# A change to a kernel

A Trainium2 kernel in Tile. Each change is traced through the code before it is run; then its result is given, and at the end why.

## The inputs

The reference program's inputs, by name, type and shape:

~~~text
L0_attn_x: float32 [4, 512, 512]
L0_attn_W_DQ: float32 [128, 512]
L0_attn_W_UQ: float32 [2048, 128]
L0_attn_W_QR: float32 [1024, 128]
L0_attn_W_DKV: float32 [128, 512]
L0_attn_W_UK: float32 [2048, 128]
L0_attn_W_UV: float32 [2048, 128]
L0_attn_W_KR: float32 [64, 512]
L0_attn_W_O: float32 [512, 2048]
L0_ffn_W1: float32 [7, 512, 512]
L0_ffn_Wg: float32 [7, 512, 512]
L0_ffn_W2: float32 [7, 512, 512]
L0_ffn_Ws1: float32 [512, 512]
L0_ffn_Wsg: float32 [512, 512]
L0_ffn_Ws2: float32 [512, 512]
L0_ffn_gate_w: float32 [512, 7]
L0_ffn_gate_b: float32 [7]
L0_ffn_biases: float32 [7]
~~~

## The kernel

This version passes the check below. Parts that the changes do not touch are left out, as marked.

~~~python
import math
from contextlib import ExitStack, nullcontext
import concourse.bass as bass
import concourse.tile as tile
from concourse import mybir
from concourse.bass import ts
from concourse.masks import make_identity, make_upper_triangular
from concourse._compat import with_exitstack
F32 = mybir.dt.float32
BF16 = mybir.dt.bfloat16
I32 = mybir.dt.int32
AF = mybir.ActivationFunctionType
ALU = mybir.AluOpType
AX = mybir.AxisListType
PSUM = bass.MemoryType.PSUM
P = 128
B, S, D = 4, 512, 512
NT = B * S
NTT = NT // P
TPB = S // P
DC = D // P
H, DH, DHR, LAT = 16, 128, 64, 128
NPAIR = H // 2
NE, TOPK, FF = 7, 3, 512
FC = FF // P
NUNIT = (NT * TOPK + NE * (S - 1)) // S
NBLK = NUNIT * TPB
SURE = NT * TOPK // S
GE = 32
LN_EPS = 1e-5
CLIP = 80.0
QK_SCALE = 1.0 / math.sqrt(DH + DHR)
PT_W = [S - kc * P for kc in range(TPB)]
@with_exitstack
# ... lines 35 to 58 left out
):
    nc = tc.nc
    keep = tc.keep_in_program_order
    x_f = x.rearrange("b s d -> (b s) d")
    out_f = out.rearrange("b s d -> (b s) d")
    const = ctx.enter_context(tc.tile_pool(name="const", bufs=1))
    ident = const.tile([P, P], F32, tag="ident", name="ident")
    make_identity(nc, ident)
    tri = const.tile([P, P], F32, tag="tri", name="tri")
    make_upper_triangular(nc, tri, 1.0, diag=True)
    ones = const.tile([P, P], F32, tag="ones", name="ones")
    nc.gpsimd.memset(ones, 1.0)
    one_row = const.tile([P, P], F32, tag="one_row", name="one_row")
    nc.gpsimd.memset(one_row, 0.0)
    for j in range(4):
        nc.gpsimd.memset(one_row[32 * j : 32 * j + 1, :], 1.0)
    acc = const.tile([P, NTT, D], F32, tag="acc", name="acc")
    xnT = const.tile([P, DC, NT], F32, tag="xnT", name="xnT")
    dram = ctx.enter_context(tc.tile_pool(name="dram", bufs=1, space=bass.MemoryType.DRAM))
    xn_d = dram.tile([NT * 4, D // 4], F32, tag="xn_d", name="xn_d")
    y_d = dram.tile([NBLK * P, D], F32, tag="y_d", name="y_d")
    m_d = dram.tile([H // 4, 7, P, D], F32, tag="m_d", name="m_d")
    pos_i = const.tile([P, NTT, TOPK], I32, tag="pos_i", name="pos_i")
    wk = const.tile([P, NTT, TOPK], F32, tag="wk", name="wk")
    idx_i = const.tile([P, 4, NBLK], I32, tag="idx_i", name="idx_i")
    es_i = const.tile([P, NUNIT], I32, tag="es_i", name="es_i")
    used_i = const.tile([P, 1], I32, tag="used_i", name="used_i")
    moe = ctx.enter_context(ExitStack())
    wb = moe.enter_context(tc.tile_pool(name="wb", bufs=1, side="right"))
    sw = moe.enter_context(tc.tile_pool(name="sw", bufs=1, side="right"))
    fps = moe.enter_context(tc.tile_pool(name="fps", bufs=2, space=PSUM))
    wbuf = [wb.tile([P, DC, D], F32, tag=f"w{i}", name=f"w{i}") for i in range(3)]
    wsum = [
        [wb.tile([P, 2, D // 2], F32, tag=f"f{i}_{k}", name=f"f{i}_{k}") for k in range(3)]
        for i in range(3)
    ]
    half = [slice(0, S // 2), slice(S // 2, S)]
    def rows(src):
        return src.rearrange("(c p) f -> p c f", p=P)
    def ffn_in(at, name, w, x_of, between):
        hp = fps.tile([P, S], F32, tag="h", name=f"h_{name}")
        gp = fps.tile([P, S], F32, tag="g", name=f"g_{name}")
        for ps, wt in ((hp, w[0]), (gp, w[1])):
            for f in range(FC):
                for c in range(DC):
                    keep(
                        nc.tensor.matmul(
                            ps[:, ts(f, P)],
                            wt[:, c, ts(f, P)],
                            x_of(c),
# ... lines 109 to 114 left out
        sl = sw.tile([P, S], F32, tag="v", name=f"sl_{name}", bufs=5)
# ... lines 116 to 119 left out
    def ffn_out(name, at_t, w, fix=lambda ins: None):
        yp = fps.tile([P, D], F32, tag="y", name=f"y_{name}")
        for f in range(FC):
            fix(
                nc.tensor.matmul(
                    yp, at_t[:, f, :], w[2][:, f, :], start=(f == 0), stop=(f == FC - 1)
                )
            )
        return yp
    def behind(eng):
        there = reversed(nc.cur_bb.bb.instructions)
        prev = next((i for i in there if i.engine == eng.engine), None)
        return tc.issue_after(prev) if prev is not None else nullcontext()
    def gather(blk, q):
        s, t = divmod(blk, TPB)
        if q == 0:
            xs[blk] = sw.tile([P, 4, P], F32, tag="xs", name=f"xs_{blk}", bufs=4)
        with behind(nc.gpsimd):
            nc.gpsimd.indirect_dma_start(
                out=xs[blk][:, q, :],
                out_offset=None,
                in_=xn_d[:, :],
                in_offset=bass.IndirectOffsetOnAxis(ap=idx_i[:, q, blk : blk + 1], axis=0),
                bounds_check=NT * 4 - 1,
            )
    xs, xT = {}, {}
    def turn(blk):
        s, t = divmod(blk, TPB)
        if t == 0:
            xT[s] = sw.tile([P, DC, S], F32, tag="x", name=f"xT_{s}") if s <= SURE else xT[SURE]
        to = xT[s][:, :, ts(t, P)].rearrange("p c (q i) -> p q c i", q=4)
        keep(nc.vector.transpose(to, xs.pop(blk).rearrange("p q (c j) -> p q c j", c=DC)))
    ORDER = (0, 1, 5, 4, 6, 2, 3)
    BANK = (0, 1, 2, 0, 2, 0, 0)
    def first_factors(add, sub, a11, a12, a21, a22, s1, s2, s4, s3):
        add(s1, a21, a22)
        sub(s2, s1, a11)
        sub(s4, a12, s2)
        sub(s3, a11, a21)
        return a11, a12, s4, a22, s1, s2, s3
    def second_factors(sub, b11, b12, b21, b22, t1, t2, t4, t3):
        sub(t1, b12, b11)
        sub(t2, b22, t1)
        sub(t4, b21, t2)
        sub(t3, b22, b12)
        return b11, b21, b22, t4, t1, t2, t3
    def seven(a, b, banks, then, fix=lambda ins: None):
        used = set()
        for p in ORDER:
# ... lines 169 to 183 left out
    last = [None]
    def load_in(dst, src):
        with tc.issue_after(last[0]) if last[0] is not None else nullcontext():
            last[0] = nc.sync.dma_start(dst, src).ins
    def load_unit(s, i, n):
        with tc.issue_after(last[0]) if last[0] is not None else nullcontext():
            e = nc.sync.value_load(es_i[0:1, s : s + 1], min_val=0, max_val=NE - 1)
            mine = (w1, wg, w2)[i][bass.ds(e, 1), :, :].rearrange("o d f -> (o d) f")
            last[0] = nc.sync.dma_start(wbuf[i][:, :, half[n]], rows(mine)[:, :, half[n]]).ins
    def turn4(dst, src, halves=False):
        for q in range(4):
            for r in range(4):
                to = dst[ts(r, 32), :, ts(q, 32)]
                if halves:
                    to = dst[ts(r, 32), :, ts(q // 2, 64)]
                    to = to.rearrange("f c (r i) -> f c i r", r=2)[:, :, ts(q % 2, 16), :]
                yield lambda to=to, q=q, r=r: keep(
                    nc.vector.transpose(to, src[ts(q, 32), :, ts(r, 32)])
                )
    V, G = nc.vector, nc.gpsimd
    def block(t):
        if len(t.shape) > 2:
            axes = " ".join("abc"[: len(t.shape) - 1])
            t = t.rearrange(f"p {axes} -> p ({axes})")
        return t.rearrange("p (j f) -> p j f", j=2)
    def blocks(t):
        return [[t[:, 2 * k : 2 * k + 2, half[n]] for n in range(2)] for k in range(2)]
    def banks_of(tag, name):
        ps = []
        for k, t in enumerate((tag, tag, "tp")):
            ps.append(block(fps.tile([P, S], F32, tag=t, name=f"{name}_{k}")))
        return ps
    def product(name, tag, a, w, done, hooks):
        banks = banks_of(tag, name)
        def kept(i, k):
            t = sw.tile([P, D], F32, tag="v", name=f"v{i}_{name}", bufs=5)
            keep(nc.scalar.copy(block(t), banks[k]))
            return block(t)
        copies = {0: (1, 0), 5: (2, 0), 4: (5, 2), 6: (3, 0)}
        sums = {1: 1, 2: 2, 3: 0}
        def then(p):
            if p in copies:
                done(copies[p][0], kept(*copies[p]))
            else:
                done(-p, banks[sums[p]])
            if p in hooks:
                hooks[p]()
        seven(a, w, banks, then, keep)
    def product_h(name, at, a, w, hooks={}, fix=lambda ins: None, more=G):
        (c11, c12), (c21, c22) = blocks(at)
        v = {}
        def silu(*blocks):
            for c in blocks:
                keep(nc.scalar.activation(c, c, AF.Silu))
        def done(i, src):
            v[i] = src
            if i == -1:
                fix(V.tensor_add(c11, src, v[1]))
            elif i == 3:
                silu(c11)
                fix(more.tensor_add(c22, v[3], v[5]))
            elif i == -2:
                fix(V.tensor_add(c12, src, v[2]))
            elif i == -3:
                silu(c12, c22)
                keep(nc.scalar.activation(c21, src, AF.Silu))
        product(f"h{name}", "h", a, w, done, hooks)
    def product_g(name, at, a, w, hooks={}, fix=lambda ins: None, more=G):
# ... lines 252 to 267 left out
        x = [block(sw.tile([P, S], F32, tag=f"as{i}", name=f"as{i}_{name}")) for i in (1, 2, 4)]
# ... lines 269 to 273 left out
    def act_tile(name):
        return sw.tile([P, FC, S], F32, tag="at", name=f"at_{name}")
    def feature_factors(i, add, sub):
        (a11, a21), (a12, a22) = blocks(wbuf[i])
        return first_factors(add, sub, a11, a12, a21, a22, *wsum[i], a21)
    def weight_factors(sub):
        (b11, b12), (b21, b22) = blocks(wbuf[2])
        return second_factors(sub, b11, b12, b21, b22, *wsum[2], b12)
    GATHER = (*range(10), *range(15, 21))
    fac, todo = {}, []
    rows_of, x_sums = {}, []
    def later(eng):
        def add(*t):
            todo.append(lambda: keep(eng.tensor_add(*t)))
        def sub(*t):
            todo.append(lambda: keep(eng.tensor_sub(*t)))
        return add, sub
    def do(n):
        for op in todo[:n]:
            op()
        del todo[:n]
    def unit_work(s, k, hi):
# ... lines 296 to 310 left out
        if n < hi:
# ... lines 312 to 319 left out
            if k in (18, 19, 20):
                if k == 18:
                    (b11, b12), (b21, b22) = blocks(xT[n])
                    if n <= SURE:
                        x_sums[:] = [
                            sw.tile([P, S], F32, tag=f"xt{i}", name=f"xt{i}_r{n}") for i in range(3)
# ... lines 326 to 331 left out
    def unit_hooks(s, stage, hi, work):
        def hook(i):
            return lambda: work(s, 7 * stage + i, hi)
        return {p: hook(i) for i, p in enumerate(ORDER)}
    with tc.tile_pool(name="rt", bufs=1) as rt, tc.tile_pool(name="fwork", bufs=2) as fw:
        gw = rt.tile([P, DC, GE], F32, tag="gw", name="gw")
        gb = rt.tile([P, NE], F32, tag="gb", name="gb")
        eb = rt.tile([P, NE], F32, tag="eb", name="eb")
        def load_x(g):
            keep(nc.sync.dma_start(acc[:, g, :], x_f[ts(g, P), :]))
        def center(mv, rs, t):
            return mv[:, t, 0:1], rs[:, t : t + 1], ALU.subtract, ALU.mult
        def norm(g0, n):
            return scaled(g0, n, *statistics(g0, n))
        def statistics(g0, n):
            mv = fw.tile([P, n, 2], F32, tag=f"mv{n}", name=f"mv_{g0}")
            for t in range(n):
                st = fw.tile([P, 6], F32, tag="st", name=f"st_{g0}_{t}")
                keep(nc.vector.bn_stats(st, acc[:, g0 + t, :]))
                keep(nc.vector.bn_aggr(mv[:, t, :], st))
            ve = fw.tile([P, n], F32, tag=f"ve{n}", name=f"ve_{g0}")
            keep(nc.vector.tensor_scalar_add(ve, mv[:, :, 1], LN_EPS))
            sd = fw.tile([P, n], F32, tag=f"sd{n}", name=f"sd_{g0}")
            keep(nc.scalar.activation(sd, ve, AF.Sqrt))
            return mv, ve, sd
        def scaled(g0, n, mv, ve, sd):
            r0 = fw.tile([P, n], F32, tag=f"r0{n}", name=f"r0_{g0}")
            keep(nc.vector.reciprocal(r0, sd))
            nt = fw.tile([P, n], F32, tag=f"nt{n}", name=f"nt_{g0}")
# ... lines 361 to 363 left out
            rs = fw.tile([P, n], F32, tag=f"rs{n}", name=f"rs_{g0}")
            keep(nc.vector.tensor_mul(rs, r0, nt))
            out = []
            for t in range(n):
                g = g0 + t
                if n == 1 or t % 2 == 0:
                    xp = fw.tile([P, 4, DC, 32], F32, tag="xp", name=f"xp_{g}")
                else:
                    xp = sw.tile([P, DC, P], F32, tag="xs", name=f"xp_{g}", bufs=4)
                    xp = xp.rearrange("p a (c j) -> p a c j", c=DC)
                if n == 1:
                    xn = sw.tile([P, D], F32, tag=("as1", "as2", "as4", "xt0")[g], name=f"xn_{g}")
# ... lines 376 to 386 left out
            xq = sw.tile([P, DC, S], F32, tag=tag, name=f"xq_{g0}")
# ... lines 388 to 393 left out
        def turn_batch(b, xq):
            for t in range(TPB):
                to = xnT[:, :, ts(b * TPB + t, P)].rearrange("p c (q i) -> p q c i", q=4)
                src = xq[:, ts(t, 4), :].rearrange("p q (c j) -> p q c j", c=DC)
                keep(nc.vector.transpose(to, src))
        def turn_x(g, xn):
            tp = fps.tile([P, DC, P], F32, tag="tp", name=f"xt_{g}")
            for c in range(DC):
                keep(nc.tensor.transpose(tp[:, c, :], xn[:, ts(c, P)], ident))
            keep(nc.scalar.copy(xnT[:, :, ts(g, P)], tp))
        def expert_of_unit(first, left, unit):
            per = [P, NUNIT, NE]
            cmp = rt.tile(per, F32, tag="cmp", name="cmp")
            es = rt.tile([P, 2, NUNIT], F32, tag="es", name="es")
# ... lines 408 to 415 left out
            full = rt.tile([P, NUNIT], F32, tag="full", name="full")
# ... lines 417 to 430 left out
            any_ = rt.tile([P, 2, NE], F32, tag="any", name="any")
            nc.vector.tensor_scalar(any_[:, 0, :], left, float(P), None, ALU.is_gt)
            nc.vector.tensor_scalar(any_[:, 1, :], left, 0.0, None, ALU.is_gt)
            n_any = rt.tile([P, 2], F32, tag="n_any", name="n_any")
            nc.vector.tensor_reduce(n_any, any_, AX.X, ALU.add)
            nc.vector.tensor_scalar(n_any[:, 1:2], n_any[:, 1:2], -1.0, None, ALU.add)
            most = rt.tile([P, 1], F32, tag="most", name="most")
# ... lines 438 to 440 left out
        def routing():
            lgT_ps = fps.tile([P, S], F32, tag="tp", name="lgT_ps")
# ... lines 443 to 453 left out
            lgT = rt.tile([P, S], F32, tag="lgT", name="lgT")
            nc.vector.tensor_copy(lgT, lgT_ps)
            yield
            lg = fps.tile([P, TPB, P], F32, tag="tp", name="lg")
# ... lines 458 to 460 left out
            def t3(tag, dt=F32):
                return rt.tile(full, dt, tag=tag, name=tag)
            def t2(tag):
                return rt.tile([P, NTT], F32, tag=tag, name=tag)
            def over_e(a):
                return a[:, :, None].to_broadcast(full)
            def over_g(a):
                return a[:, None, :].to_broadcast(full)
# ... lines 469 to 486 left out
            before = rt.tile([P, NTT, NE, NE], F32, tag="before", name="before")
# ... lines 488 to 515 left out
            all_b = rt.tile([P, NE], BF16, tag="all_b", name="all_b")
            nc.vector.tensor_copy(all_b, src[:, NTT - 1, :])
            yield
            ps = fps.tile([P, NTT, NE], F32, tag="tp", name="pos_ps")
            keep(nc.tensor.matmul(ps, below_b, sel_b, start=True, stop=False))
            keep(nc.tensor.matmul(ps, ones_b, exc_b, start=False, stop=True))
            tot = fps.tile([P, NE], F32, tag="g", name="tot_ps")
            keep(nc.tensor.matmul(tot, ones_b, all_b, start=True, stop=True))
            tot_s = rt.tile([P, NE], F32, tag="tot_s", name="tot_s")
            nc.vector.tensor_copy(tot_s, tot)
            big = rt.tile([P, NE, B], F32, tag="big", name="big")
# ... lines 527 to 532 left out
            ns = rt.tile([P, NE], F32, tag="ns", name="ns")
            nc.vector.tensor_reduce(ns, big, AX.X, ALU.add)
            first = rt.tile([P, NE + 1], F32, tag="first", name="first")
# ... lines 536 to 538 left out
            left = rt.tile([P, NE], F32, tag="left", name="left")
            nc.vector.scalar_tensor_tensor(left, ns, -float(S), tot_s, ALU.mult, ALU.add)
            key = rt.tile([P, NE], F32, tag="key", name="key")
            nc.vector.scalar_tensor_tensor(key, left, 8.0, blk_n[:, :NE], ALU.mult, ALU.subtract)
            more = rt.tile([P, NE, NE], F32, tag="more", name="more")
# ... lines 544 to 549 left out
            unit = rt.tile([P, NE], F32, tag="unit", name="unit")
            nc.vector.tensor_reduce(unit, more, AX.X, ALU.add)
            nc.vector.tensor_scalar(unit, unit, first[:, NE : NE + 1], None, ALU.add)
            off = rt.tile([P, 3, NE], F32, tag="off", name="off")
# ... lines 554 to 570 left out
            posk = rt.tile([P, NTT, TOPK], F32, tag="posk", name="posk")
# ... lines 572 to 581 left out
            ri = rt.tile(pick, I32, tag="ri", name="ri")
            si = rt.tile(pick, I32, tag="si", name="si")
            nc.vector.tensor_scalar(ri, pos_i, P - 1, None, ALU.bitwise_and)
            nc.vector.tensor_scalar(si, pos_i, 7, None, ALU.logical_shift_right)
            rf = rt.tile(pick, F32, tag="rf", name="rf")
            sf = rt.tile(pick, F32, tag="sf", name="sf")
# ... lines 588 to 590 left out
            for q in range(4):
                gs = slice(q * TPB, (q + 1) * TPB)
                oh = [P, TPB, TOPK, P]
                ohr = fw.tile(oh, BF16, tag="ohr", name=f"ohr_{q}", bufs=1)
# ... lines 595 to 601 left out
                ohs = fw.tile([P, TPB, TOPK, 2, NBLK], BF16, tag="ohs", name=f"ohs_{q}", bufs=1)
                eq = fw.tile(os_, F32, tag="eq", name=f"eq_{q}", bufs=1)
# ... lines 604 to 617 left out
                if tok is None:
                    tok = fps.tile([P, 2, NBLK], F32, tag="tp", name="tok_ps")
# ... lines 620 to 630 left out
            tg = rt.tile([P, NBLK], F32, tag="tg", name="tg")
# ... lines 632 to 637 left out
            tq = fps.tile([P, 4, NBLK], F32, tag="tp", name="tq")
# ... lines 639 to 643 left out
        def shared_in(g, between):
            at = fw.tile([P, FC, P], F32, tag="at1", name=f"at_s{g}")
            return ffn_in(at, f"s{g}", shared, lambda c: xnT[:, c, ts(g, P)], between)
        def shared_out(g, at, fix=lambda ins: None):
            yp = ffn_out(f"s{g}", at, shared, fix)
            fix(nc.vector.tensor_add(acc[:, g, :], yp, acc[:, g, :]))
        def tokens(b):
            (b11, b12), (b21, b22) = blocks(xnT[:, :, ts(b, S)])
            x, ops = [], []
            def place(i):
                t = sw if i < 3 else fw
                x.append(block(t.tile([P, S], F32, tag=f"xt{i}", name=f"xt{i}_{b}", bufs=1)))
                return x[-1]
            def sub(*t):
                keep(V.tensor_sub(*t))
# ... lines 659 to 668 left out
        def parts_of(b):
            it = tokens(b)
            return lambda: next(it)
        def product_y(b, a, w, hooks={}, fix=lambda ins: None):
            def c(t, n):
                g = b * TPB + 2 * t
                return acc[:, g : g + 2, half[n]]
            to = {1: c(0, 0), -1: c(0, 0), 2: c(0, 1), -2: c(0, 1)}
            to.update({5: c(1, 1), 3: c(1, 1), -3: c(1, 0)})
            def done(i, src):
                eng = G if i > 0 else V
                fix(eng.tensor_add(to[i], src, to[i]))
            product(f"ys{b}", "y", a, w, done, hooks)
        def load(dst, src):
            keep(nc.sync.dma_start(dst, src))
        load_x(0)
# ... lines 685 to 692 left out
        warm = fps.tile([P, TPB, P], F32, tag="y", name="warm")
        for i in range(13):
            keep(nc.tensor.matmul(warm[:, i % TPB, :], ident, ident, start=True, stop=True))
        below_b = rt.tile([P, P], BF16, tag="below_b", name="below_b")
        make_upper_triangular(nc, below_b, 1.0, diag=False)
        ones_b = rt.tile([P, P], BF16, tag="ones_b", name="ones_b")
        nc.gpsimd.memset(ones_b, 1.0)
        row_n = rt.tile([P, P], F32, tag="row_n", name="row_n")
        blk_n = rt.tile([P, NBLK], F32, tag="blk_n", name="blk_n")
        by512 = rt.tile([P, B], F32, tag="by512", name="by512")
        part_n = rt.tile([P, 1], F32, tag="part_n", name="part_n")
        for t, n, step, mul in (
            (row_n, P, 1, 0), (blk_n, NBLK, 1, 0), (by512, B, S, 0), (part_n, 1, 1, 1)
        ):
# ... lines 707 to 710 left out
        quarter_i = rt.tile([P, 1], I32, tag="quarter_i", name="quarter_i")
        quarter_n = rt.tile([P, 1], F32, tag="quarter_n", name="quarter_n")
        row_of = rt.tile([P, 4, 4, 32], F32, tag="row_of", name="row_of")
# ... lines 714 to 717 left out
        none = rt.tile([P, P], F32, tag="none", name="none")
        nc.gpsimd.memset(none, 0.0)
        nc.gpsimd.memset(gw, 0.0)
        tiles = {0: norm(0, 1)}
        turn_x(0, tiles[0])
        tiles[1] = norm(1, 1)
        def between_0():
            tiles[2] = norm(2, 1)
            turn_x(1, tiles[1])
            tiles[3] = norm(3, 1)
            for g in range(2 * TPB, NTT):
                load_x(g)
            load(gw[:, :, :NE], gate_w.rearrange("(c p) e -> p c e", p=P))
            load(gb, gate_b[None, :].to_broadcast([P, NE]))
            load(eb, biases[None, :].to_broadcast([P, NE]))
        def between():
            if t + 1 < TPB:
                turn_x(t + 1, tiles[t + 1])
                xq[t] = norm(t * TPB, TPB)
            else:
                stats[3] = statistics(3 * TPB, TPB)
                turn_batch(1, xq.pop(1))
        stats = {}
        at, xq = None, {}
# ... lines 742 to 747 left out
        def route():
            next(parts)
        def gadd(*t):
            return G.tensor_add(*t)
        def gsub(*t):
            return G.tensor_sub(*t)
# ... lines 754 to 771 left out
        def route_and_sums():
            route()
            x_of()
# ... lines 775 to 777 left out
        at_2 = fw.tile([P, FC, S], F32, tag="at2", name="at_s2", bufs=1)
# ... lines 779 to 789 left out
        def gathers(n):
            for t, q in wanted[:n]:
                gather(t, q)
            del wanted[:n]
        def first_gathers():
            route()
            gathers(2)
        one, two = (lambda n=n: gathers(n) for n in (1, 2))
# ... lines 798 to 807 left out
    aw = ctx.enter_context(tc.tile_pool(name="aw", bufs=1))
    dqT = aw.tile([P, DC, LAT], F32, tag="dqT", name="dqT")
    dkvT = aw.tile([P, DC, LAT], F32, tag="dkvT", name="dkvT")
    krT = aw.tile([P, DC, P], F32, tag="krT", name="krT")
    qrT = aw.tile([P, NPAIR, P], F32, tag="qrT", name="qrT")
    a_h = aw.tile([P, H, LAT], F32, tag="a_h", name="a_h")
    stage = ExitStack()
    sg = stage.enter_context(tc.tile_pool(name="stage", bufs=1))
    def unit_out(s, a, w, hooks):
        def to(t, n):
            at = (s * TPB + 2 * t) * P
            return y_d[at : at + 2 * P, half[n]].rearrange("(j p) f -> p j f", p=P)
        v = {}
        def done(i, src):
# ... lines 822 to 831 left out
            elif i == -3:
                t = block(sw.tile([P, D], F32, tag="v", name=f"v4_r{s}", bufs=5))
# ... lines 834 to 836 left out
    def quarters(name, n=4):
        t = sg.tile([P, DC, n, 32], F32, tag="in", name=f"in_{name}", bufs=2)
        return t, [t[ts(a, 32)] for a in range(4)]
    def nothing():
        pass
    def turn_quarters(dst, t):
        to = dst.rearrange("p c (q i) -> p (c q) i", q=4)
        turned = lambda: keep(nc.vector.transpose(to, t.rearrange("p c q j -> p (c q) j")))
        return [nothing] * 15 + [turned]
    def turn_halves(dst, t):
        steps, n = [], t.shape[2]
        for q in range(4):
            to = dst[:, :, ts(q // 2, 64)].rearrange("f c (r i) -> f c i r", r=2)
            to = to[:, :, ts(q % 2, 16), :]
            steps.append(lambda to=to, q=q: keep(nc.vector.transpose(to, t[:, :, q % n, :])))
        return [nothing] * 12 + steps
    def piece_down(name, src, dst):
        def load():
            n = src.shape[0] // 32
            t, parts = quarters(name, n)
            of = src.rearrange("(q i) (c f) -> i c q f", i=32, c=DC)
            for a, part in enumerate(parts):
                load_in(part, of[:, :, :, ts(a, 32)])
            return t
        def first(t):
            return (turn_quarters if src.shape[0] == P else turn_halves)(dst, t)
        return load, first, None
    def piece_qr(q):
        def load():
            t, parts = quarters(f"qr{q}")
            for a, part in enumerate(parts):
                src = w_qr[q * 4 * P : (q + 1) * 4 * P, ts(a, 32)]
                load_in(
                    part.rearrange("i c q j -> i (c q) j"),
                    src.rearrange("(n i) j -> i n j", i=32),
                )
            return t
        def first(t):
            return turn_halves(qrT[:, ts(q, 4), :], t)
        return load, first, None
    def four(src, q):
        return src[q * 4 * DH : (q + 1) * 4 * DH, :].rearrange("(h p) l -> p h l", p=P)
    def piece_a(q):
        def load():
            t = [sg.tile([P, 4, LAT], F32, tag=f"a{i}", name=f"in_a{q}_{i}") for i in range(2)]
            for i, src in enumerate((w_uq, w_uk)):
                load_in(t[i], four(src, q))
            return t
        def second(t):
            ap = fps.tile([P, 4, LAT], F32, tag="tp", name=f"ap_{q}")
            for k in range(4):
                keep(
                    nc.tensor.matmul(
                        ap[:, k, :], t[0][:, k, :], t[1][:, k, :], start=True, stop=True
                    )
                )
            keep(nc.scalar.copy(a_h[:, ts(q, 4), :], ap))
        return load, None, second
    uv, woT = {}, {}
    def piece_m(h):
        def load():
            if h % 4 == 0:
                uv[h // 4] = sg.tile([P, 4, LAT], F32, tag="uv", name=f"uv_{h // 4}", bufs=2)
                load_in(uv[h // 4], four(w_uv, h // 4))
            t, parts = quarters(f"m{h}")
            for a, part in enumerate(parts):
                src = w_o[:, h * DH + 32 * a : h * DH + 32 * a + 32]
                load_in(
                    part.rearrange("i c q j -> i (c q) j"),
                    src.rearrange("(n i) j -> i n j", i=32),
                )
            return t
        def first(t):
            woT[h] = sg.tile([P, DC, P], F32, tag="woT", name=f"woT_{h}", bufs=2)
            return turn_quarters(woT[h], t)
        def second(t):
            mp = fps.tile([P, D], F32, tag="y", name=f"mp_{h}")
            wo = woT.pop(h).rearrange("p c d -> p (c d)")
            keep(nc.tensor.matmul(mp, uv[h // 4][:, h % 4, :], wo, start=True, stop=True))
            if h % 2 == 0:
                mg[h // 2] = sg.tile([P, 2, D], F32, tag="mg", name=f"mg_{h // 2}", bufs=3)
            keep(nc.scalar.copy(mg[h // 2][:, h % 2, :], mp))
            if h % 4 == 3:
                assert not w_steps
                factors(h // 4, mg.pop(h // 2 - 1), mg.pop(h // 2))
        return load, first, second
    mg = {}
    def factors(q, m0, m1):
        (b11, b12), (b21, b22) = ([m[:, :, half[n]] for n in range(2)] for m in (m0, m1))
        t = [sg.tile([P, 2, D // 2], F32, tag=f"t{k}", name=f"t{k}_{q}") for k in range(3)]
        def sub(*t):
            w_steps.append(lambda: keep(V.tensor_sub(*t)))
        of = second_factors(sub, b11, b12, b21, b22, *t, b12)
        def store():
            for p, f in enumerate(of):
                with behind(nc.gpsimd):
                    nc.gpsimd.dma_start(m_d[q, p].rearrange("l (j f) -> l j f", j=2), f)
        w_steps.append(store)
# ... lines 935 to 941 left out
    STEPS = 9
    loads, firsts, seconds = {}, {}, {}
    done = 0
    for k, (_, first, second) in enumerate(pieces):
# ... lines 946 to 954 left out
    loaded, steps = {}, []
    def lat(b, i):
        return xnT[:, i, ts(b, S)]
    def project(b, psum):
        if b % 2 == 0:
            two = psum(f"pj_kr_{b}")
            for c in range(DC):
                for j in range(2):
                    r = slice(j * DHR, (j + 1) * DHR)
                    keep(
                        nc.tensor.matmul(
                            two[r, :],
                            krT[:, c, r],
                            xnT[:, c, ts(b + j, S)],
                            start=(c == 0),
                            stop=(c == DC - 1),
                        )
                    )
            raw = hw.tile([P, S], F32, tag="raw", name=f"kraw_{b}")
            keep(nc.scalar.copy(raw, two))
            turned[b] = hw.tile([P, S], F32, tag="kr", name=f"kr_{b}", bufs=1)
            rope(turned[b], raw, f"k{b}")
        ps = []
        for wT, name in ((dqT, "cq"), (dkvT, "ckv")):
            p = psum(f"pj_{name}_{b}")
            for c in range(DC):
                keep(
                    nc.tensor.matmul(
                        p, wT[:, c, :], xnT[:, c, ts(b, S)], start=(c == 0), stop=(c == DC - 1)
                    )
                )
            ps.append(p)
        keep(nc.scalar.copy(lat(b, 0), ps[0]))
        keep(nc.vector.tensor_copy(lat(b, 1), ps[1]))
        src = turned[b - b % 2][(b % 2) * DHR : (b % 2 + 1) * DHR, :]
        for j in range(2):
            keep(nc.vector.tensor_copy(lat(b, 2)[j * DHR : (j + 1) * DHR, :], src))
    turned = {}
    def turn_keys(b, psum=None):
        if psum is None:
            dst, src = (lat(b, i).rearrange("p (k f) -> p k f", k=TPB) for i in (3, 1))
            for step in turn4(dst, src):
                step()
            return
        tp = psum(f"ckvt_{b}")
        for k in range(TPB):
            keep(nc.tensor.transpose(tp[:, ts(k, P)], lat(b, 1)[:, ts(k, P)], ident))
        keep(nc.scalar.copy(lat(b, 3), tp))
    def rope(dst, raw, name):
        swap = hw.tile([P, S], F32, tag="swap", name=f"swap_{name}")
        keep(nc.vector.tensor_mul(dst, raw, tables[0]))
        for r in range(4):
            here, there = slice(32 * r, 32 * r + 32), slice(32 * (r ^ 1), 32 * (r ^ 1) + 32)
            keep(nc.vector.tensor_mul(swap[there, :], raw[here, :], tables[1][here, :]))
        keep(nc.gpsimd.tensor_sub(dst, dst, swap))
    pairs = [(b, hp) for b in range(B) for hp in range(NPAIR)]
    n = len(pairs)
    qs, pts, sus, outs = {}, {}, {}, {}
    def rotary_query(i, ps):
        b, hp = pairs[i]
        keep(nc.tensor.matmul(ps, qrT[:, hp, :], lat(b, 0), start=True, stop=True))
        raw = hw.tile([P, S], F32, tag="raw", name=f"qraw_{i}")
        qr = hw.tile([P, S], F32, tag="qr", name=f"qr_{i}", bufs=1)
        qs[i] = [qr]
        def copy():
            keep(nc.scalar.copy(raw, ps))
        def turn():
            rope(qr, raw, f"q{i}")
        return copy, turn
    def query(i, j, ps):
        b, hp = pairs[i]
        keep(nc.tensor.matmul(ps, a_h[:, 2 * hp + j, :], lat(b, 0), start=True, stop=True))
        qc = hw.tile([P, S], F32, tag=f"qc{j}", name=f"qc_{i}_{j}", bufs=1)
        qs[i].append(qc)
        def copy():
            keep(nc.scalar.copy(qc, ps))
        return copy
    def first_queries():
        copy, turn = rotary_query(0, fps.tile([P, S], F32, tag="tp", name="pq_r"))
        copy()
        turn()
        for j in range(2):
            query(0, j, fps.tile([P, S], F32, tag="y", name=f"pq_{j}"))()
    late = 4 + (done - 1) // STEPS
    def psum_moe():
        tags = iter("y y tp".split())
        def psum(name):
            return fps.tile([P, S], F32, tag=next(tags), name=name)
        return psum
    def attention_work(s):
        nonlocal hw
        if s == late:
            stage.close()
            hw = ctx.enter_context(tc.tile_pool(name="hw", bufs=2))
            for name, src in (("cosT", rope_c), ("sinT", rope_s)):
                tables.append(hw.tile([P, S], F32, tag=name, name=name, bufs=1))
# ... lines 1051 to 1059 left out
    def attention_steps(s):
        for k in loads.get(s, []):
            loaded[k] = pieces[k][0]()
        for k in firsts.get(s, []):
            steps.extend(pieces[k][1](loaded[k]))
        if s == late + 2:
            dst, src = (lat(0, i).rearrange("p (k f) -> p k f", k=TPB) for i in (3, 1))
            steps.extend(turn4(dst, src))
    QUARTER = {0: 0, 4: 1, 7: 2, 10: 3}
    POPS = (3, 2, 2, 2, 3, 3, 3, 3, 3, 3, 2, 1, 0, 0, 0, 0, 2, 2, 0, 0, 2)
    def work(s, k, hi):
        unit_work(s, k, hi)
        if k in QUARTER:
            attention_steps(4 * s + QUARTER[k])
        if k - 1 in QUARTER:
            attention_work(4 * s + QUARTER[k - 1])
        for step in steps[: POPS[k]]:
            step()
        del steps[: POPS[k]]
        for step in w_steps[:1]:
            step()
        del w_steps[:1]
    def run(lo, hi, known, work):
        for s in range(lo, hi):
            at = act_tile(f"r{s}")
            product_h(f"r{s}", at, fac["h"], fac["x"], unit_hooks(s, 0, known, work), keep, V)
            a = product_g(f"r{s}", at, fac["g"], fac["x"], unit_hooks(s, 1, known, work), keep, V)
            unit_out(s, a, fac["y"], unit_hooks(s, 2, known, work))
    hw, tables = None, []
# ... lines 1089 to 1091 left out
    with tc.If(used < SURE + 1) as few:
        at = act_tile("few").rearrange("p c (t f) -> p t c f", t=TPB)[:, 0]
        at = ffn_in(at, "few", wbuf, lambda c: xT[SURE][:, c, :P], nothing)
        y = sw.tile([P, D], F32, tag="v", name="y_few", bufs=5)
        keep(nc.scalar.copy(y, ffn_out("few", at, wbuf, keep)))
        nc.sync.dma_start(y_d[ts(SURE * TPB, P), :], y)
    with few.Else():
# ... lines 1099 to 1107 left out
    ap = ctx.enter_context(tc.tile_pool(name="ap", bufs=2))
    mw = ctx.enter_context(tc.tile_pool(name="mw", bufs=1))
    ps_s = ctx.enter_context(tc.tile_pool(name="ps_s", bufs=1, space=PSUM))
    ps_p = ctx.enter_context(tc.tile_pool(name="ps_p", bufs=3, space=PSUM))
    def psum(name):
        return ps_p.tile([P, S], F32, tag="pj", name=name)
    PT = {(0, 0): 0, (1, 0): S, (0, 2): 2 * S, (1, 2): 2 * S + 2 * P}
    PT.update({(0, 1): 3 * S, (0, 3): 3 * S + 3 * P, (1, 1): 4 * S, (1, 3): 4 * S + 3 * P})
    def scores(i):
        b = pairs[i][0]
        qr, *qc = qs.pop(i)
        bank = {}
        for j in range(2):
            bank[j, 0] = ps_s.tile([P, S], F32, tag=f"a{j}", name=f"sa_{i}_{j}")
            bank[j, 1] = bank[j, 3] = ps_s.tile([P, S], F32, tag=f"b{j}", name=f"sb_{i}_{j}")
        bank[0, 2] = ps_s.tile([P, S], F32, tag="c", name=f"sc_{i}")
        bank[1, 2] = psum(f"sd_{i}")
        def where(j, kc):
            o = 3 * P if kc == 3 else 0
            return bank[j, kc][:, o : o + PT_W[kc]]
        order = [(j, kc) for kc in (0, 2, 1, 3) for j in range(2)]
        for j, kc in order:
            keep(
                nc.tensor.matmul(
                    where(j, kc),
                    lat(b, 1)[:, ts(kc, P)],
                    qc[j][:, kc * P :],
                    start=(kc != 3),
                    stop=False,
                )
            )
        for j, kc in order:
            r = slice(j * DHR, (j + 1) * DHR)
            keep(
                nc.tensor.matmul(
                    where(j, kc),
                    lat(b, 2)[r, ts(kc, P)],
                    qr[r, kc * P :],
                    start=False,
                    stop=(kc != 1),
                )
            )
        return bank
    def weights(i, bank, then, behind):
        pt = ap.tile([P, 5 * S], F32, tag="pt", name=f"pt_{i}")
        def clip(to, src):
            keep(nc.vector.tensor_scalar(to, src, CLIP, -CLIP, ALU.min, ALU.max))
        def exp(t):
            keep(nc.scalar.activation(t, t, AF.Exp, scale=QK_SCALE))
        def mask(t, at, k=1, step=P):
            m = t[:, at : at + P]
            keep(nc.gpsimd.tensor_mul(m, m, tri))
        for j in range(2):
            a = pt[:, ts(j, S)]
            clip(a, bank[j, 0])
            exp(a)
            mask(pt, PT[j, 0])
        half = 2 * P
        for j in (1, 0):
            clip(pt[:, PT[j, 2] : PT[j, 2] + half], bank[j, 2][:, :half])
        exp(pt[:, ts(2, S)])
        for j in range(2):
            mask(pt, PT[j, 2])
        then()
        for j in range(2):
            t = pt[:, ts(3 + j, S)]
            clip(t, bank[j, 1])
            exp(t)
            mask(pt, PT[j, 1])
            mask(pt, PT[j, 3])
        behind()
        su = []
        for j in range(2):
            t = ap.tile([P, S], F32, tag="su", name=f"su_{i}_{j}", bufs=4)
            keep(nc.gpsimd.tensor_copy(t[:, :P], pt[:, PT[j, 0] : PT[j, 0] + P]))
            for kc in range(1, TPB):
                prev = pt[:, PT[j, 0] + P : PT[j, 0] + S] if kc == 1 else t[:, kc * P :]
                keep(
                    nc.gpsimd.tensor_add(
                        t[:, kc * P :], prev, pt[:, PT[j, kc] : PT[j, kc] + PT_W[kc]]
                    )
                )
            su.append(t)
        pts[i], sus[i] = pt, su
    og = {}
    def values(i, j):
        b, q = pairs[i][0], i // 2
        pt = pts[i]
        av = psum(f"av_{i}_{j}")
        for kc in range(TPB):
            keep(
                nc.tensor.matmul(
                    av[:, kc * P :],
                    lat(b, 3)[:, ts(kc, P)],
                    pt[:, PT[j, kc] : PT[j, kc] + PT_W[kc]],
                    start=(kc == 0),
                    stop=(kc == TPB - 1),
                )
            )
        if q not in og:
            og[q] = ap.tile([P, 4, S], F32, tag="og", name=f"og_{q}")
        keep(nc.scalar.copy(og[q][:, 2 * (i % 2) + j, :], av))
    def bank(tag):
        return lambda name: ps_s.tile([P, S], F32, tag=tag, name=name)
    def sums(q):
        sb = bank("a0")(f"sb_{q}")
        for j, su in enumerate(sus.pop(2 * q) + sus.pop(2 * q + 1)):
            keep(nc.tensor.matmul(sb[ts(j, 32), :], ones[:, :32], su, start=True, stop=True))
        rc = ap.tile([P, S], F32, tag="rc", name=f"rc_{q}", bufs=1)
        keep(nc.vector.reciprocal(rc, sb))
        return rc
    spread = {}
    def spread_by_dma(q, rc):
        spread[q] = []
        for j in range(4):
            rb = ap.tile([P, S], F32, tag="rb", name=f"rb_{q}_{j}", bufs=4)
            for m in range(4):
                nc.sync.dma_start(rb[ts(m, 32), :], rc[ts(j, 32), :])
            spread[q].append(rb)
    def spread_by_matmul(q, rc):
        spread[q] = []
        for j, ps in enumerate((bank("a1"), psum, psum, psum)):
            rb = ps(f"rb_{q}_{j}")
            r = ts(j, 32)
            keep(nc.tensor.matmul(rb, one_row[r, :], rc[r, :], start=True, stop=True))
            spread[q].append(rb)
    firsts_of = {}
    def divide(q):
        o = og.pop(q)
        for j, rb in enumerate(spread.pop(q)):
            keep(nc.vector.tensor_mul(o[:, j, :], o[:, j, :], rb))
        a11, a21 = (o[:, 0:2, half[t]] for t in range(2))
        a12, a22 = (o[:, 2:4, half[t]] for t in range(2))
        x = [ap.tile([P, 2, S // 2], F32, tag=f"s{k}", name=f"s{k}_{q}") for k in (1, 2, 4)]
        def add(*t):
            keep(nc.vector.tensor_add(*t))
        def sub(*t):
            keep(nc.vector.tensor_sub(*t))
        firsts_of[q] = first_factors(add, sub, a11, a12, a21, a22, *x, a21)
    def load_factors(q):
        w = []
        for p in range(7):
            w.append(mw.tile([P, 2, D // 2], F32, tag=f"m{p}", name=f"m{p}_{q}"))
        for p in ORDER:
            src = m_d[q % (H // 4), p].rearrange("l (j f) -> l j f", j=2)
            keep(nc.sync.dma_start(w[p], src))
        return w
    def project_out(q, between=None, first_added=None):
# ... lines 1256 to 1259 left out
        def c(t, n):
            g = b * TPB + 2 * t
            return acc[:, g : g + 2, half[n]]
        def kept(name, k):
            v = ap.tile([P, 2, S // 2], F32, tag=name, name=f"{name}_{q}", bufs=1)
            keep(nc.scalar.copy(v, banks[k]))
            return v
        def add(block, v):
            keep(nc.gpsimd.tensor_add(block, block, v))
        def add_bank(block, k):
            keep(nc.vector.tensor_add(block, banks[k], block))
        def store(t, cols):
            if hp == NPAIR - 2:
                g = b * TPB + 2 * t
                to = out_f[g * P : (g + 2) * P, cols].rearrange("(t p) f -> p t f", p=P)
                nc.sync.dma_start(to, acc[:, g : g + 2, cols])
        v = {}
        def then(p):
            if p == 0:
                v[1] = kept("v1", 0)
            elif p == 1:
                add_bank(c(0, 0), 1)
                add(c(0, 0), v[1])
                if first_added is not None:
                    first_added()
            elif p == 5:
                v[2] = kept("v2", 0)
                add(c(0, 1), v[2])
            elif p == 4:
                v[5] = kept("v5", 2)
                add(c(1, 1), v[5])
                if between is not None:
                    between()
            elif p == 6:
                v[3] = kept("v3", 0)
                add(c(1, 1), v[3])
                store(1, half[1])
            elif p == 2:
                add_bank(c(0, 1), 2)
                store(0, slice(0, D))
            elif p == 3:
                add_bank(c(1, 0), 0)
                store(1, half[0])
# ... lines 1303 to 1306 left out
    def fetch(g):
        picks[g] = []
        for k in range(TOPK):
            yg = ap.tile([P, D], F32, tag=f"yg{k}", name=f"yg_{g}_{k}", bufs=1)
# ... lines 1311 to 1318 left out
            )
            picks[g].append(yg)
    def combine(g):
        for k, yg in enumerate(picks.pop(g)):
            keep(
                nc.vector.scalar_tensor_tensor(
                    acc[:, g, :], yg, wk[:, g, k : k + 1], acc[:, g, :], ALU.mult, ALU.add
                )
            )
    factors_of = {0: load_factors(0)}
    for i in range(n):
        more = i + 1 < n
        even = i % 2 == 0
        q = i // 2 - 1
        held = scores(i)
        raw_copy, turn_q = rotary_query(i + 1, psum(f"pqr_{i + 1}")) if more else (nothing, nothing)
        qc_copy = query(i + 1, 0, psum(f"pq_{i + 1}_0")) if more else nothing
        weights(i, held, raw_copy, nothing if even else turn_q)
        qc_copy()
        if even and i > 0:
            spread_by_dma(q, sums(q))
        if even:
            turn_q()
        if i > 0:
            values(i - 1, 0)
        if more:
            query(i + 1, 1, psum(f"pq_{i + 1}_1"))()
        if i < 2:
            project(2 + i, psum)
        if 1 < i < 5:
            turn_keys((2, 3, 1)[i - 2], psum)
        if i > 0:
            values(i - 1, 1)
        if even and i > 2:
            project_out(q - 1, first_added=lambda: combine(q))
        if i == 1:
            combine(0)
        if even and i != 2 or i == 1:
            fetch((i + 1) // 2)
        if not even and i > 1:
            divide(q)
    q = n // 2 - 1
    def last_heads():
        combine(NTT - 1)
        values(n - 1, 0)
        values(n - 1, 1)
        last_rc.append(sums(q))
    last_rc = []
    project_out(q - 1, last_heads)
# ... lines 1368 to 1370 left out
_INS = [
# ... lines 1372 to 1375 left out
def _rope_tables():
    import numpy as np
    i = np.arange(0, DHR, 2, dtype=np.float32)
    inv_freq = np.float32(10000.0) ** (-i / np.float32(DHR))
    ang = inv_freq[:, None] * np.arange(S, dtype=np.float32)[None, :]
    cos, sin = np.cos(ang, dtype=np.float32), np.sin(ang, dtype=np.float32)
    c = np.concatenate([cos, cos, cos, cos], axis=0)
    s = np.concatenate([-sin, sin, -sin, sin], axis=0)
    return np.ascontiguousarray(c), np.ascontiguousarray(s)
def kernel(**inputs):
# ... lines 1386 to 1394 left out
    for name, a in given:
        arrays[f"in_{name}_dram"] = a
        args.append(
            nc.dram_tensor(
# ... lines 1399 to 1401 left out
    args.append(
        nc.dram_tensor("out_0_dram", (B, S, D), _mybir.dt.float32, kind="ExternalOutput").ap()
# ... lines 1404 to 1409 left out
~~~

## The check

Each version is built for the chip and then run in the instruction-level simulator with its race detector on. The run must end, and the outputs must be finite and agree with the reference within bounds. A version can fail by a data race, a semaphore race, a deadlock, NaN or inf, wrong values, a read of memory that it has not written, or a refusal by the build. The simulator fills memory that was never written with NaN and refuses most reads of bytes that still belong to an earlier tile. Tile gives a tile its slot at its first write; tiles of one tag take their slots in the order in which the code first writes them, while other ready work may be reordered; a deadlock over slots is found when the kernel is built.

## Change 1, to the kernel above

~~~diff
--- before.py
+++ after.py
@@ -31,6 +31,7 @@
 CLIP = 80.0
 QK_SCALE = 1.0 / math.sqrt(DH + DHR)
 PT_W = [S - kc * P for kc in range(TPB)]
+HP = P // 2
 @with_exitstack
 def kernel_body(
     ctx: ExitStack,
@@ -985,10 +986,15 @@
                 )
             ps.append(p)
         keep(nc.scalar.copy(lat(b, 0), ps[0]))
-        keep(nc.vector.tensor_copy(lat(b, 1), ps[1]))
+        keys_in_order(lat(b, 1), ps[1])
         src = turned[b - b % 2][(b % 2) * DHR : (b % 2 + 1) * DHR, :]
         for j in range(2):
-            keep(nc.vector.tensor_copy(lat(b, 2)[j * DHR : (j + 1) * DHR, :], src))
+            keys_in_order(lat(b, 2)[j * DHR : (j + 1) * DHR, :], src)
+    def keys_in_order(dst, src):
+        dst, src = (t.rearrange("p (k o h f) -> p k o h f", k=2, o=2, h=2) for t in (dst, src))
+        keep(nc.vector.tensor_copy(dst[:, :, 0], src[:, :, 0]))
+        for h in range(2):
+            keep(nc.vector.tensor_copy(dst[:, :, 1, h], src[:, :, 1, 1 - h]))
     turned = {}
     def turn_keys(b, psum=None):
         if psum is None:
@@ -1108,6 +1114,9 @@
     ap = ctx.enter_context(tc.tile_pool(name="ap", bufs=2))
     mw = ctx.enter_context(tc.tile_pool(name="mw", bufs=1))
     ps_s = ctx.enter_context(tc.tile_pool(name="ps_s", bufs=1, space=PSUM))
+    tri_odd = mw.tile([P, P], F32, tag="tri_odd", name="tri_odd")
+    for j in range(2):
+        keep(nc.gpsimd.tensor_copy(tri_odd[ts(j, HP), :], tri[ts(1 - j, HP), :]))
     ps_p = ctx.enter_context(tc.tile_pool(name="ps_p", bufs=3, space=PSUM))
     def psum(name):
         return ps_p.tile([P, S], F32, tag="pj", name=name)
@@ -1154,27 +1163,27 @@
             keep(nc.vector.tensor_scalar(to, src, CLIP, -CLIP, ALU.min, ALU.max))
         def exp(t):
             keep(nc.scalar.activation(t, t, AF.Exp, scale=QK_SCALE))
-        def mask(t, at, k=1, step=P):
-            m = t[:, at : at + P]
-            keep(nc.gpsimd.tensor_mul(m, m, tri))
+        def mask(j, kc):
+            m = pt[:, PT[j, kc] : PT[j, kc] + P]
+            keep(nc.gpsimd.tensor_mul(m, m, tri_odd if kc % 2 else tri))
         for j in range(2):
             a = pt[:, ts(j, S)]
             clip(a, bank[j, 0])
             exp(a)
-            mask(pt, PT[j, 0])
+            mask(j, 0)
         half = 2 * P
         for j in (1, 0):
             clip(pt[:, PT[j, 2] : PT[j, 2] + half], bank[j, 2][:, :half])
         exp(pt[:, ts(2, S)])
         for j in range(2):
-            mask(pt, PT[j, 2])
+            mask(j, 2)
         then()
         for j in range(2):
             t = pt[:, ts(3 + j, S)]
             clip(t, bank[j, 1])
             exp(t)
-            mask(pt, PT[j, 1])
-            mask(pt, PT[j, 3])
+            mask(j, 1)
+            mask(j, 3)
         behind()
         su = []
         for j in range(2):
@@ -1190,18 +1199,41 @@
             su.append(t)
         pts[i], sus[i] = pt, su
     og = {}
+    av_of = {}
+    def values_edge(i):
+        b = pairs[i][0]
+        pt = pts[i]
+        av = av_of[i] = [psum(f"av_{i}_{j}") for j in range(2)]
+        begun = set()
+        for flip in range(2):
+            for k in range(0, TPB, 2):
+                for odd in range(2):
+                    j, kc, r = odd ^ flip, k + odd, ts(odd, HP)
+                    at = PT[j, kc]
+                    keep(
+                        nc.tensor.matmul(
+                            av[j][:, kc * P : kc * P + HP],
+                            lat(b, 3)[r, ts(kc, P)],
+                            pt[r, at : at + HP],
+                            start=(j not in begun),
+                            stop=False,
+                            skip_group_check=True,
+                        )
+                    )
+                    begun.add(j)
     def values(i, j):
         b, q = pairs[i][0], i // 2
-        pt = pts[i]
-        av = psum(f"av_{i}_{j}")
+        pt, av = pts[i], av_of[i][j]
         for kc in range(TPB):
+            at = PT[j, kc]
             keep(
                 nc.tensor.matmul(
-                    av[:, kc * P :],
+                    av[:, kc * P + HP :],
                     lat(b, 3)[:, ts(kc, P)],
-                    pt[:, PT[j, kc] : PT[j, kc] + PT_W[kc]],
-                    start=(kc == 0),
+                    pt[:, at + HP : at + PT_W[kc]],
+                    start=False,
                     stop=(kc == TPB - 1),
+                    skip_group_check=True,
                 )
             )
         if q not in og:
@@ -1331,7 +1363,10 @@
         even = i % 2 == 0
         q = i // 2 - 1
         held = scores(i)
-        raw_copy, turn_q = rotary_query(i + 1, psum(f"pqr_{i + 1}")) if more else (nothing, nothing)
+        if i > 0:
+            values_edge(i - 1)
+        free = bank("a1")
+        raw_copy, turn_q = rotary_query(i + 1, free(f"pqr_{i + 1}")) if more else (nothing, nothing)
         qc_copy = query(i + 1, 0, psum(f"pq_{i + 1}_0")) if more else nothing
         weights(i, held, raw_copy, nothing if even else turn_q)
         qc_copy()
@@ -1342,7 +1377,7 @@
         if i > 0:
             values(i - 1, 0)
         if more:
-            query(i + 1, 1, psum(f"pq_{i + 1}_1"))()
+            query(i + 1, 1, free(f"pq_{i + 1}_1"))()
         if i < 2:
             project(2 + i, psum)
         if 1 < i < 5:
@@ -1360,6 +1395,7 @@
     q = n // 2 - 1
     def last_heads():
         combine(NTT - 1)
+        values_edge(n - 1)
         values(n - 1, 0)
         values(n - 1, 1)
         last_rc.append(sums(q))
~~~

### Trace

1. The hunks in order.
   - `HP = P // 2` is 64.
   - `project` writes `lat(b, 1)` and `lat(b, 2)` through `keys_in_order`.
   - `tri_odd` is a new [128,128] F32 tile in `mw`, 512 bytes per partition.
   - `mask(j, kc)` picks `tri` or `tri_odd`.
   - `values_edge` adds eight K=64 matmuls into two "pj" banks, and `values` starts at column `HP` with `start=False`.
   - The loop calls `values_edge(i - 1)` after `scores(i)`, and moves `pqr` and the second `pq` from "pj" to tag "a1".
   - `last_heads` calls `values_edge(n - 1)`.

2. `keys_in_order`: 512 = 2·2·2·64, so the rearrange fits. `dst[:, :, 0]` copies chunks 0 and 2 unchanged. For chunks 1 and 3, half h takes source half 1-h. Destination columns 128..191 receive keys 192..255, and columns 192..255 receive keys 128..191. `lat(b, 2)` gets the same permutation for both j. The copies partition all 512 columns, so nothing stays unwritten. The PSUM operand `ps[1]` is one VectorE input, which is legal. Name lookup also closes: the function is defined in the body before `project` runs.

3. Do other readers see mismatched keys? `turn_keys` builds `lat(b, 3)` from `lat(b, 1)` by either path, so its rows carry the same order. `scores` uses `lat(b, 1)` and `lat(b, 2)` with equal chunk slices. `sums` adds over all partitions with `ones[:, :32]`, and a permutation inside a chunk leaves that sum alone. This closes, as far as printed readers go.

4. `tri_odd`: rows 0..63 come from `tri[64:128]` and rows 64..127 from `tri[0:64]`. In an odd chunk row 0 holds key 64 of that chunk, whose mask row is `tri[64]`, so the mask matches. `tri` is written by `make_upper_triangular` and the two copies fill every row before `mask` reads them. The copy moves data between partition halves on GpSimd; whether that engine's plain copy does this is something the Trainium skill does not say directly. Space: the printed attention pools sum to roughly 200 KiB against about 208, so 512 bytes does not decide it.

5. The arithmetic of the split. For queries 0..63 of a chunk, only keys 0..63 survive the mask. They sit in rows 0..63 for even chunks and rows 64..127 for odd ones; `r = ts(odd, HP)` selects exactly those. Chunk 0 in `values` then covers columns 64..511, chunk 1 columns 192..511, chunk 2 columns 320..511, chunk 3 columns 448..511. Columns 128..191 get chunk 0 in full plus the chunk 1 edge. Columns 256..319 get chunks 0 and 1 plus the chunk 2 edge. The values are complete.

6. Written bits. For av[0] the first matmul is flip 0, k=0, odd=0, `start=True`; for av[1] it is flip 0, k=0, odd=1, `start=True`. Each clears the whole bank's bits once, as the Trainium skill's PSUM page describes. Later edge matmuls find clear bits and overwrite; `values` adds over the set edge columns and overwrites clear ones. Columns 64..127 are first written by chunk 0 in `values`. No sum is lost and no column stays unwritten.

7. Slots. At i=1: `sd_1`, `av_0_0` and `av_0_1` take all three "pj" slots. `pq_2_0` then waits for the `sd_1` clip, a VectorE instruction in `weights`, which needs only `scores(1)`. `pqr_2` waits in "a1" for the clip of `bank[1, 0]`, likewise VectorE work traced later. Does this cycle? Those clips need nothing from the waiting TensorE instructions. `raw_copy` follows the clips of `a` and `c`, so it does not hold them back. After `values(0, 0)` copies out, `project(3)` needs two tiles: the slots of `pq_2_0` and `av_0_0` are free. `pq_2_1` reuses "a1" after `raw_copy`. With slots from a free pool and order kept per engine, this closes. At i=2..4 `turn_keys` needs one slot and finds one.

8. In `last_heads`, both av tiles are alive together while `project_out` holds its banks. Lines 1256 to 1259, which choose those banks, are left out, so this cannot be settled.

9. The row tiles. Written out, the eight edge matmuls are:
   - (1) av[0], rows 0..63, kc 0
   - (2) av[1], rows 64..127, kc 1
   - (3) av[0], rows 0..63, kc 2
   - (4) av[1], rows 64..127, kc 3
   - (5) av[1], rows 0..63, kc 0
   - (6) av[0], rows 64..127, kc 1
   - (7) av[1], rows 0..63, kc 2
   - (8) av[0], rows 64..127, kc 3

   Within a flip, neighbours use different banks. Does the boundary also? Matmul 4 writes av[1] columns 384..447 from rows 64..127, and matmul 5 writes av[1] columns 0..63 from rows 0..63. These are disjoint row groups, the same bank and all four output quadrants.

10. What orders 4 before 5? Only the TensorE queue. The Trainium skill's page on TensorE says matmuls of different row groups run concurrently in the array, starting about 4 ns apart; in-order start and end does not prevent overlap. Its PSUM page says different row tiles may not access one bank at once, that software must synchronise, and that measured cases raise a collision or give wrong sums. Disjoint columns do not help, since the conflict is per bank and quadrant. Tile gives two TensorE instructions on one bank of one tile queue order only. `keep(` adds order and no completion wait in any printed line, and `begun` only controls `start`. The suspicion stands.

11. Comparison with other row-tiled code: the rotary half of `scores` puts j=0 in a0, c, b0 and j=1 in a1, sd, b1, so its row tiles never share a bank. `spread_by_matmul` gives each row tile its own bank. `values_edge` is the place where both row tiles write each av bank. The pair 4 and 5 occurs on every call, first at i=1.

12. Weighing: values, mask, bits and ordinary slots close. The `last_heads` slots and the cross-half GpSimd copy stay open. The fault met first on every schedule is the flip boundary, where two row tiles write one PSUM bank with nothing ordering their completion. The forecast is a race of the PSUM bank kind, with the reservation that the simulator must model row-tile concurrency to report it.

Verdict before the run: it fails with a data race (chance of passing: 36 in 100).

### Result

The version failed with a data race.

~~~text
PsumBankConflict: PSUM bank conflict (core 0): PE WRITE(av_0_1_7117) and the earlier PE WRITE(av_0_1_7117) both use PSUM bank 7, partitions 0-31, and nothing orders them: the earlier instruction is PE instruction #1709 and engine PE is only synchronized with PE instructions through #1689. PSUM collision: two Tensor Engine matmuls from different row tiles (stationary operands at SBUF partitions 64 and 0, tiling mode 64x128) write the same PSUM bank quadrant (partitions 0-127 and 0-127) without ordering. The PE array runs different row tiles of one tiling mode concurrently; on trn2 this is NRT error 1004 (PSUM_COLLISION) at 4 or more fp32 columns per matmul and silently wrong sums at 1-2 columns.
Prior Instruction I-7121 :  PE Matmult out=[dt.float32@av_0_1_7117_set+384:[[512, 128], [1, 64]]] in=[dt.float32@pt_0_7000_set+166272:[[2560, 64], [1, 64]], dt.float32@xnT_77_set+530816:[[8192, 64], [1, 128]]] start_tensor_calc=False stop_tensor_calc=False tile_size=(64, 128) tile_position=(64, 0) 
Current Instruction I-7122 :  PE Matmult out=[dt.float32@av_0_1_7117_set:[[512, 128], [1, 64]]] in=[dt.float32@pt_0_7000_set+512:[[2560, 64], [1, 64]], dt.float32@xnT_77_set+6144:[[8192, 64], [1, 128]]] start_tensor_calc=False stop_tensor_calc=False tile_size=(64, 128) tile_position=(0, 0) 
~~~

## Trying a fix

Steps 9 and 10 found this. I-7121 is matmul 4 (av_0_1, columns 384 to 447, rows 64..127); I-7122 is matmul 5 (the same bank 7, columns 0 to 63, rows 0..63). Matmuls 3 and 6 meet alike on av[0]. Each bank must have one row tile.

~~~diff
--- before.py
+++ after.py
@@ -1205,31 +1205,29 @@
         pt = pts[i]
         av = av_of[i] = [psum(f"av_{i}_{j}") for j in range(2)]
-        begun = set()
-        for flip in range(2):
-            for k in range(0, TPB, 2):
-                for odd in range(2):
-                    j, kc, r = odd ^ flip, k + odd, ts(odd, HP)
-                    at = PT[j, kc]
-                    keep(
-                        nc.tensor.matmul(
-                            av[j][:, kc * P : kc * P + HP],
-                            lat(b, 3)[r, ts(kc, P)],
-                            pt[r, at : at + HP],
-                            start=(j not in begun),
-                            stop=False,
-                            skip_group_check=True,
-                        )
+        for k in range(0, TPB, 2):
+            for j in range(2):
+                kc, r = k + j, ts(j, HP)
+                at = PT[j, kc]
+                keep(
+                    nc.tensor.matmul(
+                        av[j][:, kc * P : kc * P + HP],
+                        lat(b, 3)[r, ts(kc, P)],
+                        pt[r, at : at + HP],
+                        start=(k == 0),
+                        stop=False,
+                        skip_group_check=True,
                     )
-                    begun.add(j)
+                )
     def values(i, j):
         b, q = pairs[i][0], i // 2
         pt, av = pts[i], av_of[i][j]
         for kc in range(TPB):
+            lo = HP if kc % 2 == j else 0
             at = PT[j, kc]
             keep(
                 nc.tensor.matmul(
-                    av[:, kc * P + HP :],
+                    av[:, kc * P + lo :],
                     lat(b, 3)[:, ts(kc, P)],
-                    pt[:, at + HP : at + PT_W[kc]],
+                    pt[:, at + lo : at + PT_W[kc]],
                     start=False,
                     stop=(kc == TPB - 1),
~~~

Four edge matmuls remain, rows 0..63 only into av[0] and rows 64..127 only into av[1]. `values` takes the other four edges at K=128, where the masks leave zeros in the unwanted rows. Each bank still has one start, so every column is summed once. Tile order and slots stay as built. The remaining risk is that row-tiled edges followed by full-array matmuls on one bank conflict; `scores` already mixes these modes in the other order. Chance of passing: 86 in 100.

The patched version passed the check.

The run confirms that the patched version has no conflict and agrees with the reference; it was not run on a chip. The patch cures the fault: each `av` bank gets its K=64 matmuls from one row tile. It gives up half the split, since four of eight edges return to K=128. "Each bank must have one row tile" is too strong: a completion wait between the flips would also serve. The printed code shows no other place to mend.

## Why change 1 failed

The deciding rule is on the Trainium skill's PSUM page and in the message: different row tiles of one tiling mode may not write one bank quadrant unordered, whatever the columns. Queue order does not stop the overlap. Before the change, `values` used all 128 rows, so no row tiles existed there. A chip would be harmed too: the page gives error 1004 at 4 or more columns, and each edge matmul writes 64 (not run).

The trace in hindsight. The forecast before the first run was right. Steps 9 and 10 decided it, by listing the eight edge matmuls and asking what orders the flip boundary. Step 11's comparison with `scores` and `spread_by_matmul` holds. Recounted, step 5's column starts 64, 192, 320 and 448 and step 9's banks and rows agree with the code. Step 8 rested on left-out lines; the failing version was built and reached the simulator, and a deadlock over slots is found at the build, so that doubt is settled. The patched version keeps the cross-half GpSimd copy into `tri_odd` and passed, which settles step 4's doubt for the check, not for a chip. Step 12's reservation is settled: the simulator does model row-tile conflicts.

To carry over. When matmuls are split into row tiles with K below 128, list for each PSUM bank the start row of every matmul in issue order, across loop boundaries; two row tiles of one tiling mode need separate bank quadrants, a real wait or an explicit drain, and disjoint columns are not enough.
